# A change to a kernel

A Trainium2 kernel in raw Bass. Each change is traced through the code before it is run; then its result is given, and at the end why.

## The inputs

The reference program's inputs, by name, type and shape:

~~~text
x: float32 [16, 256, 128]
ctx_768: float32 [16, 64, 96]
L0_attn_Wqkv: float32 [384, 128]
L0_attn_Wout: float32 [128, 128]
L0_attn_bout: float32 [128]
L0_xattn_Wq: float32 [128, 128]
L0_xattn_Wk: float32 [96, 128]
L0_xattn_Wv: float32 [96, 128]
L0_xattn_Wo: float32 [128, 128]
L0_xattn_bo: float32 [128]
L0_ffn_gate_w: float32 [64, 128]
L0_ffn_gate_b: float32 [64]
L0_ffn_w1: float32 [64, 88, 128]
L0_ffn_w2: float32 [64, 128, 88]
L0_ffn_w3: float32 [64, 88, 128]
L0_ffn_ws1: float32 [176, 128]
L0_ffn_ws2: float32 [128, 176]
L0_ffn_ws3: float32 [176, 128]
L1_attn_W_qkv: float32 [128, 3072]
L1_attn_b_qkv: float32 [3072]
L1_attn_W_out: float32 [1024, 128]
L1_attn_b_out: float32 [128]
L1_xattn_Wq: float32 [128, 1024]
L1_xattn_Wk: float32 [96, 1024]
L1_xattn_Wv: float32 [96, 1024]
L1_xattn_Wo: float32 [1024, 128]
L1_xattn_bo: float32 [128]
L1_ffn_router_prob: float32 [4, 256, 4]
L1_ffn_norm_w: float32 [128]
L1_ffn_norm_b: float32 [128]
L1_ffn_q_w: float32 [128, 128]
L1_ffn_q_b: float32 [128]
L1_ffn_k_w: float32 [128, 128]
L1_ffn_k_b: float32 [128]
L1_ffn_v_w: float32 [128, 128]
L1_ffn_v_b: float32 [128]
L1_ffn_o_w: float32 [128, 128]
L1_ffn_o_b: float32 [128]
~~~

## The kernel

This version passes the check below. Parts that the changes do not touch are left out, as marked.

~~~python
import numpy as np
import concourse.bass as bass
from concourse import mybir
from contextlib import ExitStack
FP32 = mybir.dt.float32
BF16 = mybir.dt.bfloat16
I32 = mybir.dt.int32
U32 = mybir.dt.uint32
ALU = mybir.AluOpType
ACT = mybir.ActivationFunctionType
AX = mybir.AxisListType
SEQS, T, D = 16, 256, 128
TOK = SEQS * T
CTX, DC = 64, 96
E, TOPK, CAP = 64, 6, 64
FI = 88
EPS = 1e-5
ROUNDS = CAP // 8
XW = D + E
BIG = 3.0e38
AB = (0, 1)
ITERS = SEQS // 2
class Attn:
    def __init__(self, name, heads, dh, ctx=False, causal=None, scale=None):
        self.name, self.heads, self.dh, self.ctx, self.causal = name, heads, dh, ctx, causal
        self.scale = scale
        self.big = dh == 64
        self.per = 32 // dh if not self.big else 0
        self.keys = CTX if ctx else T
# ... lines 30 to 32 left out
L1X = Attn("L1X", 16, 64, ctx=True, scale=0.125)
L1F = Attn("L1F", 8, 16, scale=float(D) ** -0.5)
NESTED = [(e, D >> e) for e in range(4)]
S_STEPS = {L0: [(jp, kind) for jp in range(2) for kind in ("low", "high0", "high1")],
           L0X: [0], L1: list(range(8)), L1X: [0, 1],
           L1F: [(jp, qtile) for jp in range(2) for qtile in range(2)]}
ROUNDS_T = {L0: 4, L0X: 1, L1: 4, L1X: 2, L1F: 2}
def woven(*rows):
    spread = [((n + 0.5) / len(row), r, step) for r, row in enumerate(rows) for n, step in enumerate(row)]
    return [step for _, _, step in sorted(spread, key=lambda x: x[:2])]
def context_steps(a, s):
    return [("K", a, s, 0), ("CK", a, s, 0), ("V", a, s, 0)]
def project_steps(a, s):
    st = lambda kind, *n: [(kind, a, s, i) for i in n]
    scores = len(S_STEPS[a])
    if a is L1:
        out = st("Q", 0, 1) + st("C", 0) + st("S", 0, 1, 2, 3)
    elif a is L1X:
        out = st("S", 0, 1)
    elif a is L0X:
        out = st("Q", 0) + st("C", 0) + st("S", 0)
    else:
        out = st("Q", 0) + st("C", 0) + st("S", 0) + st("V", 0) + st("S", *range(1, scores))
    return out + st("N", 0)
def head_steps(a, s):
    out = []
    for g in range(ROUNDS_T[a]):
        out += [("T", a, s, g, k) for k in range(2 if a is L1 else 1)]
        if g:
            out.append(("P", a, s, g - 1))
    return out + [("P", a, s, ROUNDS_T[a] - 1)]
def tail_steps(a, s, meanwhile=()):
    if a.big:
        out = [("D", a, s, 0), *meanwhile, ("B", a, s, 0), ("B", a, s, 1), ("W", a, s, 0), ("W", a, s, 1)]
    else:
        out = [("A1", a, s, 0), *meanwhile, ("A2", a, s, 0), ("W", a, s, 0)]
    return out + [("L", a, s, 0)]
def fold_steps():
    return [("KA", "X", 0, i) for i in range(4)] + [("VW", "X", s, i) for s in AB for i in range(2)]
def phase1_streams():
    main = lambda s: project_steps(L0, s) + head_steps(L0, s) + tail_steps(L0, s)
    cross = lambda s: (context_steps(L0X, s) + [("XT", L0X, s, 0)] + project_steps(L0X, s) + head_steps(L0X, s)
                       + tail_steps(L0X, s))
    router = lambda s: ([("XT", "R", s, 0)] + [(k, "R", s, 0) for k in ("R1", "RN", "R2", "R3")]
                        + ([("RL", "R", s, i) for i in range(4)] if s == 1 else []))
    return [main(s) for s in AB] + [cross(s) for s in AB] + [router(s) for s in AB] + [fold_steps()]
def early_steps(s):
    st = lambda kind, *n: [(kind, L1, s, i) for i in n]
    return [("XT", L1, s, 0)] + st("K", 0, 1, 2, 3) + st("Q", 2, 3) + st("C", 1) + st("S", 4, 5, 6, 7)
def phase3_streams():
    front = lambda s: [("Z", "F", s, 0), ("Y", "F", s, 0), ("L", "F", s, 0)] + early_steps(s)
    values = lambda s: [("V", L1, s, i) for i in range(4)]
    main = lambda s: (project_steps(L1, s) + head_steps(L1, s)
                      + tail_steps(L1, s, [("CK", L1X, s, 0)])
                      + [("XT", L1X, s, 0)] + project_steps(L1X, s) + head_steps(L1X, s) + tail_steps(L1X, s)
                      + [("XT", L1F, s, 0)] + project_steps(L1F, s) + head_steps(L1F, s) + tail_steps(L1F, s))
    return [main(s) for s in AB] + [front(s) for s in AB] + [values(s) for s in AB]
# ... lines 90 to 95 left out
def interleaved(streams, turns, aheads):
    at = [n % len(stream) for n, stream in zip(aheads, streams)]
    out = []
    for turn in turns.split():
        k = "ABCDEFG".index(turn[0])
        for _ in range(int(turn[1:] or 1)):
            out.append((streams[k][at[k]], 1 if at[k] < aheads[k] else 0))
            at[k] = (at[k] + 1) % len(streams[k])
    assert sorted(map(str, out)) == sorted(str((step, 1 if i < n else 0)) for stream, n in zip(streams, aheads)
                                           for i, step in enumerate(stream))
    return out
UNIT_BANK = (0, 2, 4, 5, 6, 7)
UNITS = len(UNIT_BANK)
RINGS = {"p1": {"Q": (0, 1), "O": (2, 3), "M": (4, 5)},
# ... lines 110 to 148 left out
def turned(steps):
    out, now = set(), None
    for step in 2 * [step for step, _ in steps]:
        own = tilings(step)
        if len(own) == 2:
            own = own[::-1] if now == own[1] else own
            (out.add if own != tilings(step) else out.discard)(step)
        now = own[-1] if own else now
    return out
class Ledger:
    def __init__(self, tag, steps):
        self.use, self.per, self.ahead = {}, [0] * UNITS, dict(steps)
        self.last = [0] * UNITS
# ... lines 162 to 172 left out
    def same_unit(self, fill, other):
        return self.use[fill][0] == self.use[other][0]
def decoder_program(nc, inp, out):
    ctx = ExitStack()
    with ctx:
        def sb(name, shape, dt=FP32):
            return ctx.enter_context(nc.sbuf_tensor(name, shape, dt))
        def sem(name):
            return ctx.enter_context(nc.semaphore(name))
        def pair(name, shape, dt=FP32):
            return [sb(f"{name}{s}", shape, dt) for s in AB]
        flat = lambda t: t.rearrange("p a b -> p (a b)")
        xg = nc.dram_tensor("xg", [TOK, XW], FP32, kind="Internal").ap()
        zd = nc.dram_tensor("zd", [TOK * TOPK, D], FP32, kind="Internal").ap()
        xz = nc.dram_tensor("xz", [TOK, D], FP32, kind="Internal").ap()
        ad = nc.dram_tensor("ad", [SEQS * D, 1024], FP32, kind="Internal").ap()
        vd = nc.dram_tensor("vd", [SEQS * D, 1024], FP32, kind="Internal").ap()
# ... lines 190 to 195 left out
        tri_t = sb("tri_t", [128, 4, 128], BF16)
# ... lines 197 to 225 left out
        b1_v = w_late[:, 8192:9216]
# ... lines 227 to 247 left out
        xt_nested = pair("xt_nested", [128, T])
# ... lines 249 to 341 left out
        def fold_of(h):
            n = 8 * (h // 8) + 4 * (h % 2) + h // 2 % 4
            return fold_k[n // 6][0:DC, 128 * (n % 6):128 * (n % 6) + 128]
        psum = ctx.enter_context(nc.psum_tensor("psum", [128, 8, 512], FP32))
        weights_in = sem("weights_in")
# ... lines 347 to 393 left out
        LAYERS = {"p1": (L0, L0X), "p3": (L1, L1X, L1F)}
        CASTS_K = {L1: 1, L1X: 2, L1F: 3}
        plan = {"p1": interleaved(phase1_streams(), TURNS1, AHEAD1),
                "p3": interleaved(phase3_streams(), TURNS3, AHEAD3)}
        def carry_wait(eng):
            eng.sem_inc(passed, 1)
# ... lines 400 to 404 left out
            def __init__(self, tag, it, later=0):
                self.tag, self.it, self.later, self.y = tag, it, later, sync[tag]
            def at(self, per, n):
                return self.it * per + (self.later * per + n)
            def unit_at(self, step, i, extra):
                b, n = ledger[self.tag].use[step, i]
                per = ledger[self.tag].per[b]
                return self.it * per + ((self.later + 1 - ledger[self.tag].ahead[step]) * per + n + extra)
            def may_fill(self, step, i=0):
                return self.free(step, i), self.unit_at(step, i, 1)
            def filled(self, step, i=0):
                return self.full(step, i), self.unit_at(step, i, 1)
            def drained(self, step, i=0):
                return self.free(step, i), self.unit_at(step, i, 2)
            def follows(self, step, other, i=0, j=0):
                return ledger[self.tag].same_unit((step, i), (other, j))
            def bank(self, step, i=0):
                return psum[:, UNIT_BANK[ledger[self.tag].use[step, i][0]], :]
            def pair(self, step, i=0):
                b = UNIT_BANK[ledger[self.tag].use[step, i][0]]
                return psum[:, b:b + 2, :]
            def full(self, step, i=0):
                return self.y.full[ledger[self.tag].use[step, i][0]]
            def free(self, step, i=0):
                return self.y.free[ledger[self.tag].use[step, i][0]]
            def count(self, steps, step):
                at, ahead = place[self.tag][step]
                body, n = self.it + self.later - ahead, 0
                for other in steps:
                    p, a = place[self.tag][other]
                    n += max(0, min(ITERS, body + a + (1 if p <= at else 0)))
                return n
            def summed(self, which, s):
                last = lambda a: ("W", a, s, 1 if a.big else 0)
                return self.count([last(a) for a in LAYERS[self.tag]], last(which))
            def normed(self, which, s):
                return self.count([("L", a, s, 0) for a in LAYERS[self.tag]], ("L", which, s, 0))
            def attn(self, a, s):
                first = lambda x: ("XT" if x is L1X else "Q", x, s, 0)
                return self.count([first(x) for x in LAYERS[self.tag]], first(a))
            def q_cast(self, a, s):
                cast = lambda x: ("XT" if x is L1X else "C", x, s, 0)
                return self.count([cast(x) for x in LAYERS[self.tag]], cast(a))
            def k_cast(self, a):
                return self.at(1, 1) if self.tag == "p1" else self.at(3, CASTS_K[a])
            def narrow(self, a, s):
                if self.tag == "p3":
                    return self.once()
                steps = {L0: ("C", L0, s, 0), L0X: ("CK", L0X, s, 0)}
                return self.count(list(steps.values()), steps[a])
            def divided(self, a, s):
                return self.once() if self.tag == "p3" else self.count([("A1", x, s, 0) for x in (L0, L0X)], ("A1", a, s, 0))
            def wide(self, a):
                return self.at(2, 1 if a is L1 else 2)
            def before(self):
                return View(self.tag, self.it - 1, self.later)
            def tokens(self, s):
                return tokens_t[2 * (self.it + self.later) + s]
            def once(self):
                return self.at(1, 1)
            def first(self):
                return self.it + self.later == 0
        def previous_x(a):
            return {L0X: L0, "R": L0X, L1X: L1, L1F: L1X}[a]
        def x_source(tag, a, s):
            if a is L1:
                return x_ffn[s]
            if a == "R":
                return xs[s][:, :, 0:D]
            if a is L1F:
                return x_norm[s][:, :, :]
            return x_tok[s][:, :, :]
        def tri_queries(a):
            return 128 if a is L0 else 0
        rows64 = lambda n: slice(64 * n, 64 * n + 64)
        rows32 = lambda n: slice(32 * n, 32 * n + 32)
        def tensor_step(pe, v, step):
# ... lines 482 to 612 left out
            elif kind == "N":
                bank = v.bank(step)
                pe.wait_ge(*v.drained(("S", a, s, len(S_STEPS[a]) - 1)))
                if a is L1:
                    pe.wait_ge(*v.drained(("S", a, s, 3)))
# ... lines 618 to 900 left out
        class Absent:
            def __init__(self, pe, v):
                self.pe, self.v, self.first, self.count = pe, v, {}, [0] * UNITS
            def leave_out(self, step):
                for i in range(len(fills(step))):
                    unit = ledger[self.v.tag].use[step, i][0]
                    if not self.count[unit]:
                        self.first[unit] = step, i
                    self.count[unit] += 1
            def pass_on(self, unit):
                if self.count[unit]:
                    self.pe.wait_ge(*self.v.may_fill(*self.first[unit]))
                    self.pe.sem_inc(self.v.y.full[unit], self.count[unit])
                    self.pe.sem_inc(self.v.y.free[unit], self.count[unit])
                    self.count[unit] = 0
            def before(self, step):
                for i in range(len(fills(step))):
                    self.pass_on(ledger[self.v.tag].use[step, i][0])
# ... lines 919 to 1045 left out
        def layer_norm_sums(dve, v, s, which, src):
            y = v.y
            for t in range(2):
                last = nc.vector.bn_stats(stats_of[which][s][:, t, :], src[:, t, :])
            last.then_inc(y.stats_ready[s], 1)
            dve.wait_ge(y.stats_ready[s], v.summed(which, s))
            carry_wait(dve)
            for t in range(2):
                last = nc.vector.bn_aggr(moments_of[which][s][:, t, :], stats_of[which][s][:, t, :])
            last.then_inc(y.moments_ready[s], 1)
# ... lines 1056 to 1069 left out
        def vector_step(dve, v, step):
            kind, a, s = step[0], step[1], step[2]
            y, tt = v.y, nc.vector.tensor_tensor
            if kind == "C":
# ... lines 1074 to 1078 left out
                elif a is L0 or a is L1F:
# ... lines 1080 to 1082 left out
                    tt(km[a][s], qt[s][:, 1, :].unsqueeze(1).to_broadcast([128, n, T]),
                       mine.unsqueeze(2).to_broadcast([128, n, T]), ALU.mult).then_inc(y.k_masked[s], 1)
            elif kind == "CK":
                if a is L1X:
                    dve.wait_ge(y.fold_in[s], v.at(32, 32))
                    nc.vector.tensor_copy(a_xb[s], a_x[s]).then_inc(y.k16[s], 1)
                else:
                    dve.wait_ge(*v.drained(("K", a, s, 0)))
                    k1 = kx0[s].unsqueeze(1)
                    tt(kxb[s][:, :, :], k1.to_broadcast([128, 8, CTX]),
                       head_mask[:, 16:24].unsqueeze(2).to_broadcast([128, 8, CTX]), ALU.mult)
                    tt(km[a][s], k1.to_broadcast([128, 2, CTX]),
                       slot_mask[:, 4:6].unsqueeze(2).to_broadcast([128, 2, CTX]), ALU.mult).then_inc(y.k_masked[s], 1)
            elif kind == "V" and a in (L1, L1F):
                i, bank = step[3], v.bank(step)
                dve.wait_ge(*v.filled(step))
                if a is L1:
                    t, half = i // 2, i % 2
                    last = tt(v_big[s][:, t, 512 * half:512 * half + 512], bank[:, :],
                              b1_v[:, 512 * half:512 * half + 512], ALU.add)
                else:
                    for t in range(2):
                        last = tt(va_f[s][:, t, :, 0:16], bank[:, t * 128:(t + 1) * 128].rearrange("p (h d) -> p h d", h=8),
                                  bf_v[:, :].rearrange("p (h d) -> p h d", h=8), ALU.add)
                last.then_inc(v.free(step), 1)
            elif kind == "S":
                which, banks, pk = S_STEPS[a][step[3]], v.pair(step), peak_of[a][s]
# ... lines 1110 to 1130 left out
            elif kind == "D":
# ... lines 1132 to 1137 left out
                for i in range(2):
# ... lines 1139 to 1141 left out
                    if i == 0:
                        split(r, part, part_cols[:, 0:1], r, ALU.mult, ALU.add).then_inc(y.r_split[s], 1)
                        dve.wait_ge(y.r_split[s], v.at(6, n + 2))
                for t in range(2):
# ... lines 1146 to 1148 left out
            elif kind == "B":
# ... lines 1150 to 1154 left out
                else:
                    unit = flat(prob[s][:, 2 * i:2 * i + 2, :])
                tt(unit, unit, flat(v.pair(step)), ALU.mult).then_inc(v.free(step), 1)
            elif kind == "A1":
                dve.wait_ge(*v.filled(step))
# ... lines 1160 to 1164 left out
                tt(dst, by_head[:, :, 0:a.dh], rec_of[a][s][:, 0:n].unsqueeze(2).to_broadcast([128, n, a.dh]),
                   ALU.mult).then_inc(v.free(step), 1)
            elif kind == "W" and (step[3] or not a.big):
                step = ("W", a, s, 0)
# ... lines 1169 to 1192 left out
            elif kind == "R1":
# ... lines 1194 to 1197 left out
                dve.wait_ge(y.r_link[s], v.at(7, 1))
                nc.vector.tensor_scalar(c[:, 0:2], c[:, 4:6], -1.0, None, ALU.mult).then_inc(y.r_neg[s], 1)
            elif kind == "RN":
                link = [1]
                if v.first():
                    dve.wait_ge(weights1_in, 16 * len(loads1))
                def linked(ins):
                    link[0] += 1
                    ins.then_inc(y.r_link[s], 1)
                    dve.wait_ge(y.r_link[s], v.at(7, link[0]))
                    carry_wait(dve)
# ... lines 1209 to 1225 left out
            elif kind == "R3":
# ... lines 1227 to 1233 left out
                dve.wait_ge(*v.drained(step))
                tt(new, new, r_maskt[s][rows, :], ALU.mult).then_inc(y.r_keyed[s], 1)
                nc.vector.tensor_scalar(token_key[rows, :], token_key[rows, :], -16.0 * T, None, ALU.add).then_inc(
                    y.key_moved[s], 1)
# ... lines 1238 to 1275 left out
        def pool_step(pool, v, step):
            kind, a, s = step[0], step[1], step[2]
            y = v.y
            if kind == "Y":
                pool.wait_ge(y.f_moments_ready[s], v.once())
                nc.gpsimd.tensor_tensor(rstd_f[s][:, :], moments_f[s][:, :, 1], eps[:, 0:2], ALU.add).then_inc(
                    y.f_rstd_ready[s], 1)
                pool.wait_ge(y.f_rstd_ready[s], v.at(2, 1))
                nc.gpsimd.tensor_tensor(rstd_f[s][:, :], rstd_f[s][:, :], power[:, 0:2], ALU.pow).then_inc(
                    y.f_rstd_ready[s], 1)
            if kind == "W" and (step[3] or not a.big):
                which = a
                pool.wait_ge(y.moments_ready[s], v.summed(which, s))
                n = 4 if a is L1X else 2
                if a is L1X:
                    nc.gpsimd.tensor_tensor(rstd_of[which][s][:, 2:4], moments_of[which][s][:, :, 1], scale_v[:, 0:2], ALU.mult).then_inc(
                        y.scaled[s], 1)
                    pool.wait_ge(y.scaled[s], v.once())
                    nc.gpsimd.tensor_tensor(rstd_of[which][s][:, 2:4], rstd_of[which][s][:, 2:4], eps[:, 2:4], ALU.add)
                nc.gpsimd.tensor_tensor(rstd_of[which][s][:, 0:2], moments_of[which][s][:, :, 1], eps[:, 0:2], ALU.add).then_inc(
                    y.eps_added[s], 1)
                pool.wait_ge(y.eps_added[s], v.summed(which, s))
                nc.gpsimd.tensor_tensor(rstd_of[which][s][:, 0:n], rstd_of[which][s][:, 0:n], power[:, 0:n], ALU.pow).then_inc(
                    y.rstd_ready[s], 1)
            if kind == "Q" and step[3] == 0 or (kind, a) == ("XT", L1X):
                if a is L0:
                    pool.wait_ge(y.x_in[s], v.at(32, 32))
                elif a is L1:
                    pool.wait_ge(y.f_x_ready[s], v.once())
                else:
                    pool.wait_ge(y.x_ready[s], v.normed(previous_x(a), s))
                src = x_in[s] if a is L0 else x_ffn[s][:, :, :] if a is L1 else x_tok[s][:, :, :]
                bias = {L0: b0_o, L0X: bx_o, L1: b1_o, L1X: b1x_o}.get(a)
                bias = bf_o[:, :, :] if bias is None else bias[:, :].unsqueeze(1).to_broadcast([128, 2, D])
                add = nc.gpsimd.tensor_tensor
                if a is L1F:
                    add(res_of[a][s], src, bias, ALU.add).then_inc(y.once_added[s], 1)
                    pool.wait_ge(y.once_added[s], v.once())
                    bias = res_of[a][s]
                add(res_of[a][s], src, bias, ALU.add).then_inc(y.res_ready[s], 1)
        def load1(sp, seq, s):
            row = lambda name: inp[name][bass.ds(seq, 1), :, :]
            sp.dma_start(x_in[s], row("x").rearrange("o (t p) d -> p (o t) d", p=128)).then_inc(p1.x_in[s], 16)
            sp.dma_start(xt_in[s], row("xT").rearrange("o d t -> d (o t)")).then_inc(p1.x_in[s], 16)
        def load_context(sp, y, seq, s):
            sp.dma_start(ctx_t[s][:, :, :], inp["ctxT2"][bass.ds(seq, 1), :, :].rearrange(
                "o d (a k) -> d (o a) k", a=2)).then_inc(y.ctx_in[s], 16)
        def load_fold_context(sp, it):
            sp.dma_start(ctx_f[:, :, :], inp["ctxT2"][bass.ds(2 * it, 2), :, 0:CTX].rearrange("s d k -> d s k")).then_inc(
                p1.fold_ctx_in, 16)
        def load_fold_a(sp, seq, s):
            sp.dma_start(a_x[s], ad[bass.ds(seq * D, D), :]).then_inc(p3.fold_in[s], 16)
        def load_fold_v(sp, seq, s):
            sp.dma_start(flat(vw_x[s]), vd[bass.ds(seq * D, D), :]).then_inc(p3.fold_in[s], 16)
        def load3(sp, seq, s):
            sp.dma_start(x3_in[s][:, :, :], xz[bass.ds(seq * T, T), :].rearrange(
                "(t p) w -> p t w", p=128)).then_inc(p3.x_in[s], 16)
        def load_routed(sp, seq, s):
            sp.dma_start(routed[s].rearrange("p t k d -> p t (k d)"), zd[bass.ds(seq * T * TOPK, T * TOPK), :].rearrange(
                "(t p k) d -> p t (k d)", p=128, k=TOPK)).then_inc(p3.routed_in[s], 16)
# ... lines 1336 to 1375 left out
        def run_transfers(sp, tag):
            def body(it, aheads, left=ITERS):
                for step, ahead in plan[tag]:
                    if ahead in aheads:
                        transfer_step(sp, View(tag, it, ahead), step, left > ahead + 1)
            body(-1, (1,))
            if tag == "p1":
                sp.wait_ge(tables_out, len(tables))
                sp.dma_start(e_w1, inp["w1T"]).then_inc(w13_in, 16)
            for it in range(ITERS - 2):
                body(it, (0, 1))
            body(ITERS - 2, (0, 1), 2)
            body(ITERS - 1, (0,), 1)
        NB, CHUNKS = 8, 4
        lists = key_list[:, 0:CAP]
        both = summed[0][0:E, 0, :]
# ... lines 1392 to 1405 left out
        f_act = [flat(t[0:FI, :, :]) for t in vx]
        f_hid = [t[0:FI, 0:512].rearrange("p (i t) -> p i t", i=2) for t in va]
        F_STORES = (range(0, 7), range(7, 12), range(12, 14), range(14, 16))
        BEFORE_EXPERTS = 5
        LAST_STEPS = BEFORE_EXPERTS + CHUNKS + 1
        f_store = [p for p, seqs in enumerate(F_STORES) for _ in seqs]
        XT_BANK, UP_BANKS, Y_BANK, F_BANKS, Z_BANK = 0, (2, 3, 4), 6, (1, 5), 7
        merged = sem("merged")
        sort_link = sem("sort_link")
        slots_full = sem("slots_full")
        w13_in = sem("w13_in")
        w2_in = [sem(f"w2_in{p}") for p in AB]
        gathered = [sem(f"gathered{c}") for c in range(CHUNKS)]
        scattered = sem("scattered")
        e_xt_full = sem("e_xt_full")
        e_xt_ready = sem("e_xt_ready")
        e_h_full = sem("e_h_full")
        e_act = sem("e_act")
        e_link = sem("e_link")
# ... lines 1425 to 1427 left out
        scores_ready = sem("scores_ready")
        f_h_full = sem("f_h_full")
        f_tanh = sem("f_tanh")
        f_link = sem("f_link")
        f_h_ready = sem("f_h_ready")
        f_z_full = sem("f_z_full")
        f_z_out = sem("f_z_out")
        f_stored = [sem(f"f_stored{p}") for p in range(4)]
        p3_ready = sem("p3_ready")
        def expert_steps():
            rest = iter(range(1, SEQS))
            def shared(n):
                out = []
                for k in [k for _, k in zip(range(n), rest)]:
                    out += [("F1", k), ("F2", k - 1)]
                return out
            out = [("F1", 0), ("merge", 0)] + shared(1) + [("slots", 0)] + shared(BEFORE_EXPERTS)
            for c in range(CHUNKS):
                beside = shared(1 if c < CHUNKS - 1 else 0)
                out += [("XT", c, 0), ("XT", c, 1)] + beside[:1] + [("UP", c), ("DOWN", c, 0)] + beside[1:] + [("DOWN", c, 1)]
            return out + shared(SEQS) + [("F2", SEQS - 1)]
        def experts_tensor(pe):
# ... lines 1450 to 1452 left out
            for step in expert_steps():
                kind, c = step[0], step[1]
                if kind == "merge":
                    pe.wait_ge(p1.sorted, ITERS * 2 * ROUNDS + 1)
                    for u in AB:
                        last = mm(psum[0:E, Y_BANK, CAP * u:CAP * u + CAP], ident[:, E * u:E * u + E], lists,
                                  start=True, stop=True)
                    last.then_inc(merged, 1)
                elif kind == "slots":
                    pe.wait_ge(sort_link, 2 * ROUNDS - 1)
                    for u in AB:
                        last = mm(psum[64 * u:64 * u + 64, Y_BANK, 0:32], final, ident[0:E, u:E:2], start=True, stop=True)
                    last.then_inc(slots_full, 1)
                elif kind == "F1":
                    if c:
                        pe.wait_ge(f_h_ready, c)
                    for i in range(4):
                        last = mm(psum[0:FI, F_BANKS[i // 2], 256 * (i % 2):256 * (i % 2) + 256], ws13[:, i, :], tokens_t[c],
                                  start=True, stop=True)
                        if i == 1:
                            last.then_inc(f_h_full, 1)
                    last.then_inc(f_h_full, 1)
                elif kind == "F2":
                    pe.wait_ge(f_h_ready, c + 1)
                    if c:
                        pe.wait_ge(f_z_out, c)
                    for t in range(2):
                        z, rows = psum[:, Z_BANK, 128 * t:128 * t + 128], slice(128 * t, 128 * t + 128)
# ... lines 1481 to 1493 left out
                elif kind == "UP":
                    pe.wait_ge(e_xt_ready, 2 * c + 2)
                    if c == 0:
                        pe.wait_ge(w13_in, 16 * (len(raws) + 4))
                    for n in range(NB):
                        pair = 4 * c + n // 2
# ... lines 1500 to 1524 left out
        def experts_scalar(act):
            for step in expert_steps():
# ... lines 1527 to 1530 left out
                elif kind == "F2":
                    act.wait_ge(f_z_full, c + 1)
                    nc.scalar.copy(tokens_t[c], psum[:, Z_BANK, 0:256]).then_inc(f_z_out, 1)
                elif kind == "XT":
                    act.wait_ge(e_xt_full, 2 * c + step[2] + 1)
# ... lines 1536 to 1569 left out
        def experts_vector(dve):
            ts, fused, tt = nc.vector.tensor_scalar, nc.vector.scalar_tensor_tensor, nc.vector.tensor_tensor
            links = [0]
            def linked(ins):
                links[0] += 1
                ins.then_inc(sort_link, 1)
                dve.wait_ge(sort_link, links[0])
            for step in expert_steps():
                kind, c = step[0], step[1]
                if kind == "merge":
                    dve.wait_ge(merged, 1)
                    cur, spare = psum[0:E, Y_BANK, 0:2 * CAP], [both_b, both]
                    for r in range(ROUNDS):
                        top = final[:, 8 * r:8 * r + 8]
                        linked(nc.vector.max(top, cur))
                        if r < ROUNDS - 1:
                            nxt = spare[r % 2]
                            linked(nc.vector.match_replace(nxt, top, cur, 0.0))
                            cur = nxt
                elif kind == "slots":
                    dve.wait_ge(slots_full, 1)
                    linked(nc.vector.tensor_copy(slot_key, psum[:, Y_BANK, 0:32]))
                    ts(slot_hi, slot_key, 3, None, ALU.arith_shift_right)
                    linked(ts(slot_lo, slot_key, 7, None, ALU.bitwise_and))
                    linked(ts(slot_key, slot_hi, -1.0, float(TOK), ALU.mult, ALU.add))
                    ts(x_row, slot_key, float(TOK - 1), None, ALU.min)
                    linked(ts(slot_key, slot_key, float(TOPK), None, ALU.mult))
                    linked(tt(z_row, slot_key, slot_lo, ALU.add))
                elif kind == "F1":
                    h1, h3 = [psum[0:FI, b, :] for b in F_BANKS]
                    hid = flat(f_hid[c % 2])
                    dve.wait_ge(f_tanh, c + 1)
                    if c >= 2:
                        dve.wait_ge(f_z_full, c - 1)
                    fused(hid, f_act[c % 2], 1.0, h1, ALU.add, ALU.mult).then_inc(f_link, 1)
                    dve.wait_ge(f_link, c + 1)
                    dve.wait_ge(f_h_full, 2 * c + 2)
                    fused(hid, hid, 0.5, h3, ALU.mult, ALU.mult).then_inc(f_h_ready, 1)
                    if c >= LAST_STEPS:
                        prepare_tables(c - LAST_STEPS)
# ... lines 1610 to 1616 left out
                elif kind == "UP":
                    for q in range(4):
# ... lines 1619 to 1621 left out
                        dve.wait_ge(e_act, pair + 1)
                        fused(h, h, 1.0, bank[:, 0:256], ALU.add, ALU.mult).then_inc(e_link, 1)
                        dve.wait_ge(e_link, pair + 1)
                        fused(h, h, 0.5, bank[:, 256:512], ALU.mult, ALU.mult).then_inc(e_h_ready, 1)
                elif kind == "DOWN":
                    n = slice(4 * step[2], 4 * step[2] + 4)
                    dve.wait_ge(scores_ready, c + 1)
                    dve.wait_ge(e_y_full, 2 * c + step[2] + 1)
                    tt(e_y[c][:, n, :], psum[:, Y_BANK, :].rearrange("p (n d) -> p n d", n=4),
                       score[c][:, n].unsqueeze(2).to_broadcast([128, 4, D]), ALU.mult).then_inc(e_y_ready, 1)
        def experts_pool(pool):
            pool.wait_ge(sort_link, 2 * ROUNDS + 4)
            pool.wait_ge(zeroed, 24 * 16)
            for q in AB:
                pool.wait_ge(p1.out_done[q], ITERS * 16 + 1)
            pool.wait_ge(p1.fold_kept, 128 * ITERS)
            for c in range(CHUNKS):
                for n in range(NB):
                    j = NB * c + n
                    pool.indirect_dma_start(
                        out=e_x[c][:, n, :], out_offset=None, in_=xg[:, :],
                        in_offset=bass.IndirectOffsetOnAxis(ap=x_row[:, j:j + 1].bitcast(U32), axis=0),
                    ).then_inc(gathered[c], 16)
            for c in range(CHUNKS):
                for n in range(NB):
                    j = NB * c + n
                    if n % 4 == 0:
                        pool.wait_ge(e_y_ready, 2 * c + n // 4 + 1)
                    pool.indirect_dma_start(
                        out=zd[:, :], out_offset=bass.IndirectOffsetOnAxis(ap=z_row[:, j:j + 1].bitcast(U32), axis=0),
                        in_=e_y[c][:, n, :], in_offset=None, bounds_check=TOK * TOPK - 1, oob_is_err=False,
                    ).then_inc(scattered, 16)
        def experts_transfers(sp):
# ... lines 1655 to 1661 left out
            for dst, name in late3:
                sp.dma_start(dst, dram(name)).then_inc(weights_in, 16)
            for step in expert_steps():
                kind, c = step[0], step[1]
                if kind == "F2":
                    sp.wait_ge(f_z_out, c + 1)
                    sp.dma_start(xz[c * T:c * T + T, :].rearrange("(t p) w -> p t w", p=128),
                                 tokens_t[c].rearrange("p (t w) -> p t w", t=2)).then_inc(f_stored[f_store[c]], 16)
                    if c == LAST_STEPS - 1:
                        sp.wait_ge(p1.fold_kept, 128 * ITERS)
                        sp.wait_ge(e_h_full, 4 * CHUNKS)
                        sp.wait_ge(f_stored[0], 16 * len(F_STORES[0]))
                        for s in AB:
                            load3(sp, s, s)
                            load_fold_a(sp, s, s)
                        load_fold_v(sp, 0, 0)
                        sp.dma_start(w1_o, dram("L1_Wout")).then_inc(weights_in, 16)
                    if c == SEQS - 4:
                        sp.wait_ge(scattered, 4 * 16 * NB)
                        for s in sorted(AB, key=lambda s: place["p3"]["Z", "F", s, 0]):
                            load_routed(sp, s, s)
                        sp.wait_ge(f_stored[1], 16 * len(F_STORES[1]))
                        load_fold_v(sp, 1, 1)
                        sp.dma_start(b1_v, dram("b1_v")).then_inc(weights_in, 16)
                elif kind == "UP" and c == 2:
                    sp.wait_ge(e_h_full, 4 * c + 4)
                    sp.dma_start(w1_qkv, dram("L1_Wqkv")).then_inc(weights_in, 16)
                elif kind == "DOWN" and step[2] == 1 and c < 2:
                    sp.wait_ge(e_y_full, 2 * c + 2)
                    sp.dma_start(e_w2[c], inp["w2T"][:, 32 + 16 * c:48 + 16 * c, :]).then_inc(w2_in[c], 16)
        loads1 = [(b0_o[:, :], "L0_bout"), (wx_o, "L0_Wo")]
        loads1 += [(w0_o[64 * u:64 * u + 64, :], ("L0_Wout", u)) for u in range(2)]
        loads1 += [(wx_q[:, :], "L0_Wq"), (wx_kv[:, 0:128], "L0_Wk"), (wx_kv[:, 128:256], "L0_Wv"),
                   (bx_o[:, :], "L0_bo"), (gate_w[:, :], "gate_w"), (gate_b[:, :], "gate_b"),
                   (token_key, "token_key"), (ws13[:, :, :], "ws13"), (ws2[:, :, :], "ws2")]
        small3 = [(b1_qk[:, :], "b1_qk"), (b1_o[:, :], "L1_bout"), (b1x_o[:, :], "L1_bo"), (bf_cols[:, :], "bf_cols")]
        late3 = [(wf_qkv[:, 0:128], "q_w"), (wf_qkv[:, 128:256], "k_w"), (wf_qkv[:, 256:384], "v_w"), (bf_v[:, :], "v_b")]
        wide3 = [(w1_qkv, "L1_Wqkv"), (b1_v, "b1_v"), (w1_o, "L1_Wout")]
# ... lines 1700 to 1702 left out
                  (ones_g[:, :, :, :], "ones_g"), (stage, "spread_b"), (part_cols[:, :], "part_cols"),
                  (upper[:, :], "upper")]
        tri_x = flat(prob[0][:, 4:6, :]).rearrange("p (x k) -> p x k", x=4)
        moved = [(own_head[r:r + 32, :], inp["ident"][r:r + 32, r:r + 16]) for r in range(0, 128, 32)]
        moved += [(tri_x[rows32(n), x, :], inp["tri"][rows32(n ^ x)]) for x in range(1, 4) for n in range(4)]
        consts_in = sem("consts_in")
        first_in = sem("first_in")
        weights1_in = sem("weights1_in")
        columns_set = sem("columns_set")
        masks_made = sem("masks_made")
        cleared = sem("cleared")
        def dram(name):
            if isinstance(name, tuple):
                return inp[name[0]].rearrange("(j u e) o -> u j e o", u=2, e=16)[name[1]]
            if name in ("L1_Wout", "L1_Wo"):
                return inp[name].rearrange("(c p) o -> p c o", p=128)
            return inp[name]
        tables = [("turn", raw, turned, i) for raw, turned in ((raw_k, turned_k), (raw_q, turned_q), (raw_v, turned_v)) for i in AB]
        tables += [("keys", None, None, i) for i in range(4)] + [("values", None, u, i) for u in AB for i in AB]
        def tables_tensor(pe):
            pe.wait_ge(w13_in, 16 * len(raws))
            for b in (4, 5):
                pe.wait_ge(p1.free[b], ledger["p1"].per[b] + 1)
            for n, (what, raw, of, i) in enumerate(tables):
# ... lines 1727 to 1739 left out
                last.then_inc(tables_full, 1)
            pe.wait_ge(tables_out, len(tables))
        def tables_scalar(act):
            for n, (what, raw, of, i) in enumerate(tables):
# ... lines 1744 to 1756 left out
        def _(sp):
            for s in AB:
                for sems in (p1.out_done, p1.key_moved, p3.out_done):
                    sp.sem_inc(sems[s], 1)
            sp.dma_start(w0_qkv[:, :], dram("L0_Wqkv")).then_inc(first_in, 16)
            for s in AB:
                load1(sp, s, s)
            for dst, name in consts:
                sp.dma_start(dst, dram(name)).then_inc(consts_in, 16)
            for s in AB:
                load_context(sp, p1, s, s)
            for dst, name in loads1:
                sp.dma_start(dst, dram(name)).then_inc(weights1_in, 16)
            load_fold_context(sp, 0)
            sp.wait_ge(cleared, 1)
            for dst, name in raws:
                sp.dma_start(dst, dram(name)).then_inc(w13_in, 16)
            for dst, name in small3:
                sp.dma_start(dst, dram(name)).then_inc(weights_in, 16)
            for e, m in NESTED:
                p = 64 * (e % 2)
                o_w = inp["o_w"].rearrange("(j i d) o -> i j d o", i=2, d=16)
                sp.dma_start(wf_o[0:max(16, m // 2), e, 0:m], o_w[0, 0:max(1, m // 32), :, 0:m]).then_inc(weights_in, 16)
                if m > 16:
                    sp.dma_start(wf_o[64:64 + m // 2, e, 0:m], o_w[1, 0:m // 32, :, 0:m]).then_inc(weights_in, 16)
                sp.dma_start(bf_o[p:p + 64, e // 2, 0:m], inp["o_b"][p:p + 64, 0:m]).then_inc(weights_in, 16)
            sp.wait_ge(cleared, 2)
            zrows = zd.rearrange("(n p r) d -> n p (r d)", p=128, r=8)
            for n in range(24):
                sp.dma_start(zrows[n], zeros).then_inc(zeroed, 16)
            run_transfers(sp, "p1")
            experts_transfers(sp)
            for p in range(4):
                sp.wait_ge(f_stored[p], 16 * len(F_STORES[p]))
            run_transfers(sp, "p3")
            for s in AB:
                sp.wait_ge(p3.out_done[s], ITERS * 16 + 1)
        N3 = len(small3) + len(late3) + len(wide3) + 3 * len(NESTED) - 1
        def run_phase(eng, tag, do_step, prepare=None):
            begun = []
            def body(it, aheads):
                left = 1 - aheads[0]
                absent = Absent(eng, View(tag, it, left))
                for step, ahead in plan[tag]:
                    if ahead in aheads:
                        if do_step is tensor_step:
                            if tag == "p1" and it == -1 and (step[0], step[1]) != ("Q", L0) and not begun:
                                eng.wait_ge(weights1_in, 16 * len(loads1))
                                begun.append(step)
                            absent.before(step)
                        do_step(eng, View(tag, it, ahead), step)
                    elif do_step is tensor_step:
                        absent.leave_out(step)
                if left == 0:
                    for unit in range(UNITS):
                        absent.pass_on(unit)
            body(-1, (1,))
            if prepare:
                prepare(eng)
            for it in range(ITERS - 1):
                body(it, (0, 1))
            body(ITERS - 1, (0,))
        @block.tensor
        def _(pe):
            pe.wait_ge(first_in, 16)
            run_phase(pe, "p1", tensor_step, tables_tensor)
            experts_tensor(pe)
            pe.wait_ge(p3_ready, 1)
            run_phase(pe, "p3", tensor_step)
        @block.scalar
        def _(act):
            for dst, src in moved:
                act.dma_start(dst, src).then_inc(consts_in, 16)
            act.wait_ge(first_in, 16)
            nc.scalar.activation(warm[:, :], w0_qkv[:, 0:1], ACT.Exp)
            act.wait_ge(columns_set, 2)
            run_phase(act, "p1", scalar_step, tables_scalar)
            experts_scalar(act)
            act.wait_ge(p3_ready, 1)
            run_phase(act, "p3", scalar_step)
        @block.vector
        def _(dve):
# ... lines 1839 to 1843 left out
            for s in AB:
# ... lines 1845 to 1847 left out
                last = ms(peak_x[s], 0.0)
            last.then_inc(columns_set, 1)
            for s in AB:
                ms(r_sel[s], BIG)
            dve.wait_ge(columns_set, 1)
            for s in AB:
                ms(va0[s][:, :, :, 8:9], 1.0)
                ms(va0[s][:, :, :, 40:41], 1.0)
                for i in range(2):
                    last = ms(va_x[s][64 * i:64 * i + 64, :, 32 * i + 16:32 * i + 17], 1.0)
            last.then_inc(columns_set, 1)
            dve.wait_ge(consts_in, 16 * (len(consts) + len(moved)))
            nc.vector.tensor_reduce(slot_mask[:, 0:4], head_mask[:, 0:16].rearrange("p (j i) -> p i j", i=4), axis=AX.X,
                                    op=ALU.add)
            nc.vector.tensor_reduce(slot_mask[:, 4:6], head_mask[:, 16:24].rearrange("p (j i) -> p i j", i=2), axis=AX.X,
                                    op=ALU.add)
            ts(ident_inf[:, :], ident[:, :], 1.0e28, None, ALU.mult)
            ts(tri_s[:, 0, :], tri[:, 0:128], -250.0, None, ALU.mult)
            ts(tri_s[:, 1:3, :], tri_x[:, 1:3, 0:128], -250.0, None, ALU.mult)
            ts(neg_ident[:, :], ident[:, :], -1.0, None, ALU.mult)
            ts(tri_t[:, 0, :], tri[:, 128:256], -250.0, None, ALU.mult)
            ts(tri_t[:, 1:4, :], tri_x[:, 1:4, 128:256], -250.0, None, ALU.mult).then_inc(masks_made, 1)
            dve.wait_ge(masks_made, 1)
            run_phase(dve, "p1", vector_step)
            experts_vector(dve)
            ms(w_shared[:, 0:4 * FI], 0.0)
            dve.wait_ge(f_z_full, SEQS - 1)
            ms(va_f[0], 1.0)
            dve.wait_ge(f_stored[2], 16 * len(F_STORES[2]))
            for s in AB:
                ms(xt_nested[s][:, :], 0.0)
            dve.wait_ge(weights_in, 16 * N3)
            dve.wait_ge(f_z_full, SEQS)
            ms(w_shared[:, 4 * FI:512], 0.0)
            ms(va_f[1], 1.0).then_inc(p3_ready, 1)
            run_phase(dve, "p3", vector_step)
        @block.gpsimd
        def _(pool):
            nc.gpsimd.memset(eps[:, 0:2], EPS)
            nc.gpsimd.memset(eps[:, 2:4], EPS * EPS)
            nc.gpsimd.memset(power[:, :], -0.5)
            nc.gpsimd.memset(scale_v[:, :], 1.0 + EPS)
            nc.gpsimd.memset(wf_o[:, :, :], 0.0)
            nc.gpsimd.memset(bf_o[:, :, :], 0.0).then_inc(cleared, 1)
            nc.gpsimd.memset(zeros, 0.0).then_inc(cleared, 1)
            for s in AB:
                nc.gpsimd.memset(shift[s][:, :, :], 0.0)
                nc.gpsimd.memset(rdiag[s][:, :, :], 0.0)
            copy = nc.gpsimd.tensor_copy
            pool.wait_ge(consts_in, 16 * (len(consts) + len(moved)))
            copy(sel_h[:, :, :], own_head[:, :].unsqueeze(2).to_broadcast([128, 16, 128]))
            copy(ident_b[:, :], ident[:, :])
            copy(upper_b[:, :], upper[:, :])
            copy(spread_b[:, :, :], stage).then_inc(tables_ready, 1)
            pool.wait_ge(weights1_in, 16 * len(loads1))
            run_phase(pool, "p1", pool_step)
            experts_pool(pool)
            pool.wait_ge(p3_ready, 1)
            for p in range(4):
                pool.wait_ge(f_stored[p], 16 * len(F_STORES[p]))
            run_phase(pool, "p3", pool_step)
def constants():
    c = {}
    p = np.arange(128)
    c["ident"] = np.eye(128, dtype=np.float32)
    tri = (p[None, :] > p[:, None]).astype(np.float32)
    c["tri"] = np.concatenate([tri, tri.T], 1)
    c["head_mask"] = np.concatenate([p[:, None] // 8 == np.arange(16)[None], p[:, None] // 16 == np.arange(8)[None]],
                                    1).astype(np.float32)
    r = np.arange(32)
    u = np.arange(2)
    g = r[None, None, :] % 8 == 2 * np.arange(4)[None, :, None] + u[:, None, None]
    c["ones_g"] = np.broadcast_to(g, (128, 2, 4, 32)).copy()
    c["ones_u"] = (p[:, None, None, None] // 64 == u[None, :, None, None]) * g[None]
    own = (r[None] // 4 % 2 == np.array([[0], [1], [2]])) | (np.arange(3)[:, None] == 2)
    c["pick_sum"] = (p[:, None, None] == 32 * (r % 4) + 31) & own[None]
    row, part = p[:, None, None] % 64, p[:, None, None] % 32 // 8
    n = np.arange(4)[None, :, None]
    c["spread_s"] = (row == 32 * (n // 2) + 4 * (n % 2) + p[None, None, :] // 32 + 8 * part) & (part < 3)
    n = np.arange(8)[None, :, None]
    c["spread_b"] = (row == 32 * (n % 2) + 2 * (n // 2) + p[None, None, :] // 64 + 8 * part) & (part < 3)
    c["part_cols"] = -1.0 * (p[:, None] % 32 // 8 >= np.array([[1, 2]]))
    e = np.arange(E)
    c["upper"] = (p[:, None] % E < e[None, :]).astype(np.float32)
    c["token_key"] = 8.0 * (TOK - np.arange(T)[None, :] - T * (p[:, None] // E))
    return {k: np.ascontiguousarray(a, dtype=np.float32) for k, a in c.items()}
# ... lines 1934 to 1954 left out
def kernel(**inputs):
# ... lines 1956 to 1960 left out
    for name, a in {**laid_out(given), **constants()}.items():
        a = np.ascontiguousarray(a)
        arrays[f"in_{name}"] = a
        args[name] = nc.dram_tensor(f"in_{name}", a.shape, mybir.dt.from_np(a.dtype), kind="ExternalInput").ap()
    out = nc.dram_tensor("out", (SEQS, T, D), FP32, kind="ExternalOutput").ap()
# ... lines 1966 to 1969 left out
~~~

## The check

Each version is built for the chip and then run in the instruction-level simulator with its race detector on. The run must end, and the outputs must be finite and agree with the reference within bounds. A version can fail by a data race, a semaphore race, a deadlock, NaN or inf, wrong values, a read of memory that it has not written, or a refusal by the build. The simulator fills memory that was never written with NaN and refuses most reads of bytes that still belong to an earlier tile.

## Change 1, to the kernel above

~~~diff
--- before.py
+++ after.py
@@ -1097,6 +1097,8 @@
                 i, bank = step[3], v.bank(step)
                 dve.wait_ge(*v.filled(step))
                 if a is L1:
+                    if v.first():
+                        dve.wait_ge(bias_in, 16)
                     t, half = i // 2, i % 2
                     last = tt(v_big[s][:, t, 512 * half:512 * half + 512], bank[:, :],
                               b1_v[:, 512 * half:512 * half + 512], ALU.add)
@@ -1285,6 +1287,10 @@
                     y.f_rstd_ready[s], 1)
             if kind == "W" and (step[3] or not a.big):
                 which = a
+                if a is L1X and v.first():
+                    for p in range(4):
+                        pool.wait_ge(f_stored[p], 16 * len(F_STORES[p]))
+                    nc.gpsimd.memset(xt_nested[s][:, :], 0.0)
                 pool.wait_ge(y.moments_ready[s], v.summed(which, s))
                 n = 4 if a is L1X else 2
                 if a is L1X:
@@ -1412,7 +1418,6 @@
         XT_BANK, UP_BANKS, Y_BANK, F_BANKS, Z_BANK = 0, (2, 3, 4), 6, (1, 5), 7
         merged = sem("merged")
         sort_link = sem("sort_link")
-        slots_full = sem("slots_full")
         w13_in = sem("w13_in")
         w2_in = [sem(f"w2_in{p}") for p in AB]
         gathered = [sem(f"gathered{c}") for c in range(CHUNKS)]
@@ -1434,6 +1439,7 @@
         f_z_out = sem("f_z_out")
         f_stored = [sem(f"f_stored{p}") for p in range(4)]
         p3_ready = sem("p3_ready")
+        bias_in = sem("bias_in")
         def expert_steps():
             rest = iter(range(1, SEQS))
             def shared(n):
@@ -1462,7 +1468,7 @@
                     pe.wait_ge(sort_link, 2 * ROUNDS - 1)
                     for u in AB:
                         last = mm(psum[64 * u:64 * u + 64, Y_BANK, 0:32], final, ident[0:E, u:E:2], start=True, stop=True)
-                    last.then_inc(slots_full, 1)
+                    last.then_inc(merged, 1)
                 elif kind == "F1":
                     if c:
                         pe.wait_ge(f_h_ready, c)
@@ -1587,7 +1593,7 @@
                             linked(nc.vector.match_replace(nxt, top, cur, 0.0))
                             cur = nxt
                 elif kind == "slots":
-                    dve.wait_ge(slots_full, 1)
+                    dve.wait_ge(merged, 2)
                     linked(nc.vector.tensor_copy(slot_key, psum[:, Y_BANK, 0:32]))
                     ts(slot_hi, slot_key, 3, None, ALU.arith_shift_right)
                     linked(ts(slot_lo, slot_key, 7, None, ALU.bitwise_and))
@@ -1682,7 +1688,7 @@
                             load_routed(sp, s, s)
                         sp.wait_ge(f_stored[1], 16 * len(F_STORES[1]))
                         load_fold_v(sp, 1, 1)
-                        sp.dma_start(b1_v, dram("b1_v")).then_inc(weights_in, 16)
+                        sp.dma_start(b1_v, dram("b1_v")).then_inc(bias_in, 16)
                 elif kind == "UP" and c == 2:
                     sp.wait_ge(e_h_full, 4 * c + 4)
                     sp.dma_start(w1_qkv, dram("L1_Wqkv")).then_inc(weights_in, 16)
@@ -1709,7 +1715,6 @@
         first_in = sem("first_in")
         weights1_in = sem("weights1_in")
         columns_set = sem("columns_set")
-        masks_made = sem("masks_made")
         cleared = sem("cleared")
         def dram(name):
             if isinstance(name, tuple):
@@ -1791,7 +1796,7 @@
             run_transfers(sp, "p3")
             for s in AB:
                 sp.wait_ge(p3.out_done[s], ITERS * 16 + 1)
-        N3 = len(small3) + len(late3) + len(wide3) + 3 * len(NESTED) - 1
+        N3 = len(small3) + len(late3) + len(wide3) - 1 + 3 * len(NESTED) - 1
         def run_phase(eng, tag, do_step, prepare=None):
             begun = []
             def body(it, aheads):
@@ -1866,16 +1871,13 @@
             ts(tri_s[:, 1:3, :], tri_x[:, 1:3, 0:128], -250.0, None, ALU.mult)
             ts(neg_ident[:, :], ident[:, :], -1.0, None, ALU.mult)
             ts(tri_t[:, 0, :], tri[:, 128:256], -250.0, None, ALU.mult)
-            ts(tri_t[:, 1:4, :], tri_x[:, 1:4, 128:256], -250.0, None, ALU.mult).then_inc(masks_made, 1)
-            dve.wait_ge(masks_made, 1)
+            ts(tri_t[:, 1:4, :], tri_x[:, 1:4, 128:256], -250.0, None, ALU.mult).then_inc(columns_set, 1)
+            dve.wait_ge(columns_set, 3)
             run_phase(dve, "p1", vector_step)
             experts_vector(dve)
             ms(w_shared[:, 0:4 * FI], 0.0)
             dve.wait_ge(f_z_full, SEQS - 1)
             ms(va_f[0], 1.0)
-            dve.wait_ge(f_stored[2], 16 * len(F_STORES[2]))
-            for s in AB:
-                ms(xt_nested[s][:, :], 0.0)
             dve.wait_ge(weights_in, 16 * N3)
             dve.wait_ge(f_z_full, SEQS)
             ms(w_shared[:, 4 * FI:512], 0.0)
@@ -1903,8 +1905,6 @@
             run_phase(pool, "p1", pool_step)
             experts_pool(pool)
             pool.wait_ge(p3_ready, 1)
-            for p in range(4):
-                pool.wait_ge(f_stored[p], 16 * len(F_STORES[p]))
             run_phase(pool, "p3", pool_step)
 def constants():
     c = {}
~~~

### Trace

1. Hunks in order.
- `vector_step`, `V` of L1: adds `dve.wait_ge(bias_in, 16)` on first trips, before `b1_v` is read.
- `pool_step`, `W` of L1X, first trip: four `f_stored` waits and a memset of `xt_nested[s]`, [128, 256] FP32.
- `slots_full` is removed. The second PE increment goes to `merged`, and DVE waits for 2.
- `bias_in` is declared, and the `b1_v` DMA increments it instead of `weights_in`.
- `masks_made` is removed. Its increment goes to `columns_set`, with a wait for 3.
- `N3` drops by one.
- DVE loses its `f_stored[2]` wait and both `xt_nested` memsets.
- Pool loses its four `f_stored` waits in front of p3.

2. `N3`: do waits and increments agree? Increments of `weights_in` are small3 4, late3 4, and `w1_qkv` and `w1_o` 2. NESTED has m = 128, 64, 32, 16, which gives four `wf_o`, three second `wf_o` and four `bf_o`, 11 in all. The sum is 21. `N3 = 4 + 4 + 3 - 1 + 12 - 1 = 21`. `wait_ge(weights_in, 16 * N3)` asks for 336, and exactly 336 arrive. The count closes.

3. `bias_in`: one DMA adds 16, so `wait_ge(bias_in, 16)` takes only the full count. The L1 V steps run for s = 0, 1 and i = 0..3. `first()` is `it + later == 0`, which is true for the copy at it = -1 with later 1, or at it = 0 with later 0. All eight first-sequence-pair steps wait, and later trips follow in DVE order. The printed reader of `b1_v` is this branch alone. SP issues the DMA at `c == SEQS - 4`, before p3, without needing anything from p3, so no cycle forms.

4. `merged`: who can meet `merged >= 1`? The merge matmul alone, because the slots matmul waits `sort_link, 2 * ROUNDS - 1` = 15. Those 15 are 8 `max` and 7 `match_replace`, all issued after DVE passed `merged >= 1`. After that, `merged` = 2 needs the slots increment. Pool waits `sort_link` for 2*8 + 4 = 20. DVE gives 15 + copy + `slot_lo` + `slot_key` + `slot_key` = 19, + `z_row` = 20. That is unchanged and closes.

5. `columns_set`: DVE increments after the `peak_x` memsets, after the `va_x` memsets, and now after `tri_t`. Waits are 1, then 3 on DVE, and 2 on ACT. The third increment comes from the same DVE queue after the second, so it cannot stand in for an absent second one. VectorE is strict FIFO by the Trainium skill's PSUM page. The final wait of 3 still covers the mask tables as `masks_made` did.

6. The moved memset: is it in front of the writer and readers of `xt_nested`? Stream `main` has `tail_steps(L1X, s)` and then `("XT", L1F, s, 0)`. On Pool the memset is issued before `eps_added` and before the `pow` that increments `rstd_ready`. The Pool queue is FIFO, and each core goes through its share in order, so the completion of `pow` on all eight cores lies behind the memset. The normalisation of L1X needs that rstd, and L1F's transpose needs the normalised x. The consuming lines in `layer_norm_apply` and `scalar_step` are left out. The chain is the one by which rstd itself is made safe.

7. Does the memset overwrite live data later? It is guarded by `v.first()`, so it happens once per s, before the first L1F of that s. Each s has its own tile. FP32 SBUF memset is legal on GpSimd. The old memset waited for `f_stored[2]` (sequences 12 and 13), which suggests that `tokens_t[12]` and `[13]` share these bytes. The new code waits `f_stored[p], 16 * len(F_STORES[p])` for all p, with targets 112, 80, 32 and 32. Their stores are issued by SP before it enters p3, so Pool cannot deadlock there. The PE reads of F1 come before the ACT write of F2, which comes before the store, so those are covered too.

8. What else did the old waits order? The `b1_v` DMA was issued after `wait_ge(scattered, 512)` and `wait_ge(f_stored[1], 80)`, so `weights_in` at `N3` implied both. `f_stored[2]` also implied the scatter, since c = 13 is stored after it. Now `p3_ready` implies neither: `w1_o` goes out at c = 9 (LAST_STEPS = 5 + 4 + 1 = 10) and `w1_qkv` at UP 2. Can p3 overwrite `e_y` while a scatter reads it?

9. The front stream starts with Z, which consumes `routed`. `load_routed` is issued after the same `scattered` wait. `early_steps`, the L1 Q steps, L1's residual (`f_x_ready`), V and everything behind them depend on `x_ffn`. So L1 compute of either s lies behind the routed load, and therefore behind the scatter. L1X's CK comes later, in `tail_steps(L1)`. Z's own wait line is left out, but its operand arrives only through that DMA. The suspicion closes on data dependence.

10. Sequences 7 to 11 (`f_stored[1]`): SP itself waits for them before writing `vw_x[1]` and `b1_v`. `load_fold_v(sp, 1, 1)` and the bias DMA remain behind that wait, and their readers wait `fold_in` or `bias_in`. Those two destinations are ordered as before. The full token aliases are left out.

11. Sequences 14 and 15 (`f_stored[3]`): formerly Pool passed them before any Y, so `f_rstd_ready`, `x_ffn` and `res_of[L1]` stood behind those stores. Now Pool's Y, the L1 residual, L1's W and the L1X residual may run first. Does one of these buffers share bytes with `tokens_t[14]` or `[15]`? `tokens_t` and `res_of` are declared in left-out lines. In phase 3 a tile such as `x_norm` would be written only behind the `rstd_ready` of L1X, which the new waits cover. A tile such as `x_ffn` would not be covered. No printed line decides this, and nothing printed shows an overlap.

12. DVE's remaining setup: `va_f[0]` is after `f_z_full` 15 and `va_f[1]` after 16, matching the parity of `f_hid[c % 2]`. Its lost `f_stored[2]` wait stood after `va_f[0]`, so that memset lost nothing. `va_f[1]` keeps its `f_z_full` 16 wait.

13. Weighing: counts, semaphore reuse and the moved memset all close. The riskiest new freedom is step 11, where early p3 writes are no longer behind the stores of sequences 14 and 15. A data race there is possible but not shown. For the new memset the closing line is `pool.wait_ge(f_stored[p], 16 * len(F_STORES[p]))`. The forecast is a pass, with a data race as the main alternative.

Verdict before the run: it passes the check (chance of passing: 66 in 100).

### Result

The version failed with a data race.

~~~text
PsumBankConflict: PSUM bank conflict (core 0): PE WRITE(psum) and the earlier Activation READ(psum) both use PSUM bank 7, partitions 0-31, and nothing orders them: the earlier instruction is Activation instruction #651 and engine PE is only synchronized with Activation instructions through #650.
Prior Instruction I-16989 : ACT TensorCopy wait:S[f_z_full]>=16 out=[dt.float32@x_out1_set:[[256, 128], [1, 256]]] in=[dt.float32@psum_set+3584:[[4096, 128], [1, 256]]]  update:S[f_z_out]++1
Current Instruction I-6975 :  PE Matmult wait:S[p3_free5]>=1 out=[dt.float32@psum_set+3584:[[4096, 128], [1, 128]]] in=[dt.float32@ident_set:[[128, 128], [1, 128]], dt.float32@x3_in1_set:[[256, 128], [1, 128]]] start_tensor_calc=True stop_tensor_calc=True is_transpose=True tile_size=(128, 128) tile_position=(0, 0) 
~~~

## Trying a fix

The message sets a PE transpose of `x3_in1` into PSUM bank 7, waiting for `p3_free5` at 1, against Activation #651, the `F2` copy of sequence 15: it waits for `f_z_full` at 16 and raises `f_z_out`. `Z_BANK` is 7, and so is `UNIT_BANK[5]`. PE's last `F2` waits for `f_z_out` at 15 only; `p3_ready` stands behind `f_z_full` 16, which PE raises before that copy reads. Formerly Pool passed `f_stored[3]`, hence both last copies, before any `Y`; PE likely inherited this through `f_rstd_ready` and `x_ffn` in left-out lines. Deleting Pool's waits before p3 set the fault off. Phase 3 needs the copy's completion, not its store. Waiting for `f_z_out` at 16 before `p3_ready` supplies that to PE, DVE and Pool alike, and implies `f_z_full` 16.

~~~diff
--- before.py
+++ after.py
@@ -1880,5 +1880,5 @@
             ms(va_f[0], 1.0)
             dve.wait_ge(weights_in, 16 * N3)
-            dve.wait_ge(f_z_full, SEQS)
+            dve.wait_ge(f_z_out, SEQS)
             ms(w_shared[:, 4 * FI:512], 0.0)
             ms(va_f[1], 1.0).then_inc(p3_ready, 1)
~~~

Sixteen `F2` copies raise `f_z_out` to exactly 16, and none of them needs `p3_ready`, so no cycle forms. Each copy follows its `f_z_full` wait, so the memsets of `w_shared` and `va_f[1]` stay behind PE's last reads. Bank 7 is then free for PE. The remaining risk is a second fault: an early p3 write over token bytes whose store the removed waits covered, in left-out tiles. A pass is somewhat more likely than not. Chance of passing: 66 in 100.

The patched version passed the check.

The pass confirms that the missing order was the copy's completion before PE's first phase 3 write of bank 7, and that no second fault shows in this check; the patched version was not run on a chip. The cure keeps every hunk of the change. Besides PE, it holds DVE's last two memsets and Pool behind that copy; a wait for `f_z_out` at 16 in PE's own queue would also order the two named instructions. The try's sentence that phase 3 needs the copy's completion and not its store holds for bank 7 alone. By the message the copy writes `x_out1`, whose bytes the store then reads, so a phase 3 write of those bytes must still follow the store, and the moved memset keeps its four `f_stored` waits. The route through `f_rstd_ready` and `x_ffn` remains a guess at left-out lines.

## Why change 1 failed

The deciding rule is the PSUM page's in the Trainium skill: two engines on one bank and quadrant are not arbitrated, so the first reader must have finished before the next engine writes. `f_z_full` at 16, behind which `p3_ready` stood, is raised by PE itself, and a wait on it says nothing of ACT's read. Before the change, Pool's `f_stored[3]` target of 32 covered it. By that page, an overlap on the chip raises `PSUM_COLLISION`, and the copy of sequence 15 could come out wrong.

The trace in hindsight. Step 11 went wrong. It saw that "formerly Pool passed them before any Y", then asked only whether an SBUF buffer shares bytes with `tokens_t[14]` or `[15]`. It assumed that a wait on stores guards only the stored bytes. Such a wait also implies ACT's PSUM read before the store.

No step listed the banks at the phase change, although `Z_BANK`, `UNIT_BANK` and the last waits of PE and DVE were printed. Neither of the other former routes reached 16: the `b1_v` load is issued after `f_z_out` 13, and `f_stored[2]` ends at 14.

Step 13 repeated the narrow view. Step 11's possible SBUF race did not show: the patched version keeps the same Pool waits removed and passes. The sums of steps 2 and 4 recount correctly.

To carry over. When a wait is removed, follow it back through everything that had to finish before the increments it counts, here from the store to the copy that fed it. For every PSUM bank and quadrant that both phases use, find which remaining wait puts one engine's last access before another engine's first access in the next phase.
